# Cross-attention with residual, then a top-2 mixture-of-experts feed-forward layer

A Trainium2 kernel in raw Bass, and a series of changes to it. Each change is traced through the code, then its result is given.

The kernel first runs attention over 64 batch items as a software pipeline: `slots` gives the tensor, vector, scalar and pool engines the slots t = -4 to 64, with t = 4 to 59 inside a `Fori` loop and `j` as t modulo 4. In a slot the tensor engine computes scores, values, transposes and the projection into the PSUM banks `SB`, `QB` and `WB`; the scalar and vector engines drain those banks into SBUF buffers that are mostly doubled by `j % 2`, and the pool engine computes `rstd` and `xb`. A second phase runs the feed-forward layer over 16 groups of 4 items in chunks of 128 hidden columns. The sync engine loads the inputs other than `sel` and stores `X`. All order between engines comes from counting semaphores, whose expected values are mostly written as functions of the slot or group number.

## The inputs

The reference program's inputs, by name, type and shape:

~~~text
x: float32 [64, 128, 128]
ctx_768: float32 [64, 77, 96]
L0_xattn_w_q: float32 [128, 1024]
L0_xattn_w_kv: float32 [96, 2048]
L0_xattn_w_out: float32 [1024, 128]
L0_xattn_b_out: float32 [128]
L0_ffn_router_w: float32 [8, 128]
L0_ffn_w1: float32 [8, 176, 128]
L0_ffn_w2: float32 [8, 128, 176]
L0_ffn_w3: float32 [8, 176, 128]
L0_ffn_sw1: float32 [176, 128]
L0_ffn_sw2: float32 [128, 176]
L0_ffn_sw3: float32 [176, 128]
~~~

## The kernel

This version passes the check below.

~~~python
import numpy as np
import concourse.bass as bass
from concourse import mybir
from contextlib import ExitStack
NB, NQ, D = 64, 128, 128
NK, DC = 77, 96
H, DH = 16, 64
E, I, TOPK = 8, 176, 2
GB = 4
NG = NB // GB
HK = H * NK
KR = 96
FU = (E + 1) * I
FC = -(-FU // 128)
FP = FC * 128
SP = [(0, 6), (6, 12), (12, 16)]
OP = [(0, 6), (6, 11), (11, 16)]
GR = 16
EPS = 1e-5
VBOOST = 128.0
TINY = 2.0 ** -60
BIG = 3.0e38
def program(nc, x_d, ctx_d, ctxflat_d, wq_d, wk_d, wv_d, wo_d, bo_d, rw_d, w1_d, w3_d, w2_d, sel_d,
            ident_d, rank_d, out_d):
    F, R, HF, BF, U = (mybir.dt.float32, mybir.dt.float32r, mybir.dt.float16, mybir.dt.bfloat16,
                       mybir.dt.uint32)
    ACT, ALU, AX = mybir.ActivationFunctionType, mybir.AluOpType, mybir.AxisListType
    ds = bass.ds
    stack = ExitStack()
    with stack:
        def sb(name, shape, dt=F):
            return stack.enter_context(nc.sbuf_tensor(name, shape, dt))
        def bank(name):
            return stack.enter_context(nc.psum_tensor(name, [128, 512], F))
        def sem(name):
            return stack.enter_context(nc.semaphore(name))
        X = sb("X", [128, NB, D])
        ctx_raw = sb("ctx_raw", [DC, NB * NK])
        a_hi = sb("a_hi", [128, H * D], R)
        a_lo = sb("a_lo", [128, H * D], R)
        wv_hi = sb("wv_hi", [DC, H * DH], R)
        wv_lo = sb("wv_lo", [DC, H * DH], R)
        wo = sb("wo", [128, 8, D])
        G = sb("G", [128, 2 * GB, H, NK])
        cg_hi = sb("cg_hi", [DC, GB * NK], R)
        cg_lo = sb("cg_lo", [DC, GB * NK], R)
        cv_hi = sb("cv_hi", [DC, 2, NK], R)
        cv_lo = sb("cv_lo", [DC, 2, NK], R)
        xln = sb("xln", [128, 2, D])
        xT = sb("xT", [128, 2, NQ])
        P = sb("P", [128, 2, HK])
        pt_hi = sb("pt_hi", [128, 2, H * NQ], HF)
        pt_lo = sb("pt_lo", [128, 2, H * NQ], HF)
        v_hi = sb("v_hi", [KR, 2, H, DH + 1], HF)
        v_lo = sb("v_lo", [KR, 2, H, DH + 1], HF)
        O = sb("O", [128, 2, H * DH])
        OT = sb("OT", [128, 2, 8, NQ])
        xb = sb("xb", [128, 2, D])
        bo = sb("bo", [128, D])
        top = sb("top", [128, 2, H])
        rec = sb("rec", [128, 2, H])
        bn = sb("bn", [128, 6])
        mv = sb("mv", [128, 2, 2])
        ve = sb("ve", [128, 4])
        rstd = sb("rstd", [128, 2])
        half = sb("half", [128, 4])
        ident = sb("ident", [128, 128])
        w1_hi = sb("w1_hi", [128, FP], R)
        w1_lo = sb("w1_lo", [128, FP], R)
        w3_hi = sb("w3_hi", [128, FP], R)
        w3_lo = sb("w3_lo", [128, FP], R)
        rw = sb("rw", [128, E])
        rw_hi = sb("rw_hi", [128, E], R)
        rw_lo = sb("rw_lo", [128, E], R)
        sel = sb("sel", [128, FP], BF)
        amax = sb("amax", [128, 2])
        amall = sb("amall", [128, 2])
        sc = sb("sc", [128, 8])
        rank = sb("rank", [128, GB, E])
        wq_raw = O[0:DH, :, :].rearrange("p a n -> p (a n)")
        wk_raw = OT[0:DH, :, :, :].rearrange("p a c n -> p (a c n)")
        P_flat = P[:, :, :].rearrange("p a n -> p (a n)")
        wv_raw, wo_raw = P_flat[0:DC, 0:H * DH], P_flat[:, H * DH:2 * H * DH]
        w1_raw = pt_hi[:, :, :].rearrange("p a n -> p (a n)").bitcast(F)
        w3_raw = pt_lo[:, :, :].rearrange("p a n -> p (a n)").bitcast(F)
        G_flat = G[:, :, :, :].rearrange("p b h k -> p (b h k)")
        NF = NB * NK * DC // 128
        flat = G_flat[:, GB * HK:GB * HK + NF]
        w2 = P_flat[:, 0:FP].rearrange("p (c n) -> p c n", c=FC)
        NT = GB * NQ
        hid = G_flat[:, 0:FC * NT].rearrange("p (c n) -> p c n", c=FC)
        silu = G_flat[:, FC * NT:FC * NT + 2 * NT].rearrange("p (c n) -> p c n", c=2)
        gated = G_flat[:, (FC + 2) * NT:(FC + 4) * NT].rearrange("p (c n) -> p c n", c=2)
        x2T_hi, x2T_lo = a_hi, a_lo
        y2 = O[:, :, :].rearrange("p a n -> p (a n)")
        x2 = y2[:, 0:NT].rearrange("p (b n) -> p b n", b=GB)
        lgT = y2[0:E, NT:2 * NT]
        small = y2[:, 2 * NT:4 * NT]
        gate_rows = OT[:, 0, :, :].rearrange("p c n -> p (c n)")[:, 0:GB * 128]\
            .rearrange("p (b n) -> p b n", b=GB)
        gT = sb("gT", [128, 2 * NT], BF)
        SB = [bank(f"S{p}") for p in range(3)]
        QB = [bank(f"Q{p}") for p in range(2)]
        WB = [bank(f"W{p}") for p in range(3)]
        names = ("ld_x0 ld_x1 ld_x2 ld_ctx ld_ctx_rest ld_flat ld_qk ld_wv ld_wo ld_w1 ld_w3 ld_rw ld_id ld_sel ld_w2 ld_bo "
                 "ld_rank st_out amax_done amax_all scale_step wv_lo_done wo_done a_mm a_hi_done a_lo_done wv_hi_done "
                 "w1_hi_done w3_hi_done rw_hi_done w_lo_done half_set ones_set pt_zero "
                 "s_S s_V s_G s_O s_PT s_T s_out s_xT "
                 "a_G a_Vhi a_exp a_PThi a_T a_xT a_cg a_cv "
                 "d_max d_sub d_Vlo d_rec d_On d_PTlo d_res d_bn d_aggr d_xln d_cg d_cv p_ve p_rstd p_xb "
                 "b_x2T b_lgT b_lg b_gT b_a b_b b_g b_y "
                 "c_x2hi c_lgT c_gT c_silu v_x2lo v_bn v_aggr v_x2 v_gate v_step v_gated v_hid v_out q_rstd q_ve gt_zero").split()
        s = {n: sem(n) for n in names}
        FIRST, LOOP0, LOOP1, LAST = -4, 4, NB - GB, NB
        def on(t, lo, hi):
            return not isinstance(t, int) or lo <= t < hi
        def at_slot(t, *which):
            return isinstance(t, int) and t in which
        def wait(eng, name, value):
            if not isinstance(value, int) or value > 0:
                eng.wait_ge(s[name], value)
        def apart(eng):
            eng.nop(nofuse=True)
        def slots(eng, slot):
            for t in range(FIRST, LOOP0):
                slot(t, t % GB)
            with eng.Fori(1, LOOP1 // GB) as g:
                for j in range(GB):
                    slot(g * GB + j, j)
            for t in range(LOOP1, LAST + 1):
                slot(t, t % GB)
        def q_bank(j, c):
            return (5 * j + (0, 1, 3, 4)[c]) % 2
        def x_bank(j):
            return (5 * j + 2) % 2
        block = stack.enter_context(nc.Block())
        @block.sync
        def _(sp):
            sp.dma_start(wk_raw[:, 0:H * DC], wk_d).then_inc(s["ld_qk"], 16)
            sp.dma_start(wq_raw, wq_d).then_inc(s["ld_qk"], 16)
            sp.dma_start(ctx_raw[:, 0:GB * NK], ctx_d[:, 0:GB * NK]).then_inc(s["ld_ctx"], 16)
            sp.dma_start(ident[:, :], ident_d).then_inc(s["ld_id"], 16)
            sp.dma_start(X[:, 0:GB, :], x_d[:, 0:GB, :]).then_inc(s["ld_x0"], 16)
            sp.dma_start(flat, ctxflat_d).then_inc(s["ld_flat"], 16)
            sp.dma_start(wv_raw, wv_d).then_inc(s["ld_wv"], 16)
            sp.dma_start(wo_raw, wo_d).then_inc(s["ld_wo"], 16)
            sp.dma_start(bo[:, :], bo_d).then_inc(s["ld_bo"], 16)
            sp.dma_start(ctx_raw[:, GB * NK:], ctx_d[:, GB * NK:]).then_inc(s["ld_ctx_rest"], 16)
            sp.dma_start(w1_raw[:, 0:FP], w1_d).then_inc(s["ld_w1"], 16)
            sp.dma_start(w3_raw[:, 0:FP], w3_d).then_inc(s["ld_w3"], 16)
            sp.dma_start(rw[:, :], rw_d).then_inc(s["ld_rw"], 16)
            sp.dma_start(rank[:, :, :], rank_d).then_inc(s["ld_rank"], 16)
            sp.dma_start(X[:, GB:2 * GB, :], x_d[:, GB:2 * GB, :]).then_inc(s["ld_x1"], 16)
            sp.dma_start(X[:, 2 * GB:, :], x_d[:, 2 * GB:, :]).then_inc(s["ld_x2"], 16)
            sp.wait_ge(s["s_PT"], 4 * NB)
            sp.dma_start(w2, w2_d).then_inc(s["ld_w2"], 16)
            with sp.Fori(0, NG) as g:
                sp.wait_ge(s["v_out"], g + 1)
                sp.dma_start(out_d[:, ds(g * GB, GB), :], X[:, ds(g * GB, GB), :]).then_inc(s["st_out"], 16)
            sp.wait_ge(s["st_out"], 16 * NG)
        @block.gpsimd
        def _(pool):
            pool.dma_start(sel[:, :], sel_d).then_inc(s["ld_sel"], 16)
            pool.memset(half[:, :], -0.5).then_inc(s["half_set"], 1)
            for c in range(2):
                pool.wait_ge(s["amax_done"], c + 1)
                nc.gpsimd.partition_all_reduce(amall[:, c:c + 1], amax[:, c:c + 1], 128,
                                               bass.bass_isa.ReduceOp.max).then_inc(s["amax_all"], 1)
            pool.wait_ge(s["ld_bo"], 16)
            pool.wait_ge(s["half_set"], 1)
            def slot(t, j):
                if on(t, -2, NB - 2):
                    wait(pool, "d_aggr", t + 3)
                    apart(pool)
                    pool.tensor_scalar(ve[:, 0:1], mv[:, j % 2, 1:2], EPS, 1.0, ALU.add, ALU.mult).then_inc(s["p_ve"], 1)
                    pool.wait_ge(s["p_ve"], t + 3)
                    pool.tensor_tensor(rstd[:, j % 2:j % 2 + 1], ve[:, 0:1], half[:, 0:1], ALU.pow).then_inc(s["p_rstd"], 1)
                if on(t, 0, NB):
                    if isinstance(t, int):
                        pool.wait_ge(s[("ld_x0", "ld_x1", "ld_x2")[min(t // GB, 2)]], 16)
                    if at_slot(t, LOOP0 - 1):
                        pool.wait_ge(s["ld_x2"], 16)
                    wait(pool, "d_res", t - 1)
                    pool.tensor_tensor(xb[:, j % 2:j % 2 + 1, :], X[:, ds(t, 1), :], bo[:, :].rearrange("p (a n) -> p a n", a=1),
                                       ALU.add).then_inc(s["p_xb"], 1)
            slots(pool, slot)
            with pool.Fori(0, NG) as g:
                pool.wait_ge(s["v_aggr"], g + 1)
                apart(pool)
                pool.tensor_scalar(ve[:, 0:4], small[:, 1:2 * GB:2], EPS, 1.0, ALU.add, ALU.mult).then_inc(s["q_ve"], 1)
                pool.wait_ge(s["q_ve"], g + 1)
                pool.tensor_tensor(small[:, 8:8 + GB], ve[:, 0:4], half[:, :], ALU.pow).then_inc(s["q_rstd"], 1)
        @block.scalar
        def _(act):
            for q in range(4):
                act.wait_ge(s["a_mm"], q + 1)
                act.activation(a_hi[0:DC, q * 512:(q + 1) * 512], [*SB, QB[0]][q][0:DC, :], ACT.Copy,
                               scale=DH ** -0.5).then_inc(s["a_hi_done"], 1)
            def slot(t, j):
                if on(t, FIRST, NB - GB) and j == 0:
                    if isinstance(t, int):
                        act.wait_ge(s["ld_ctx" if t == FIRST else "ld_ctx_rest"], 16)
                    wait(act, "s_G", 4 * (t + 4))
                    apart(act)
                    act.activation(cg_hi[:, :], ctx_raw[:, ds((t + 4) * NK, GB * NK)], ACT.Copy).then_inc(s["a_cg"], 1)
                if on(t, -1, NB - 1):
                    wait(act, "s_V", 2 * t)
                    apart(act)
                    act.activation(cv_hi[:, (j + 1) % 2, :], ctx_raw[:, ds((t + 1) * NK, NK)], ACT.Copy).then_inc(s["a_cv"], 1)
                def v_high(k):
                    wait(act, "s_V", 2 * t + k + 1)
                    if k == 0:
                        wait(act, "s_O", 3 * (t - 1))
                    act.activation(v_hi[0:NK, j % 2, 8 * k:8 * k + 8, 0:DH],
                                   WB[k][0:NK, :].rearrange("p (h n) -> p h n", h=8), ACT.Copy).then_inc(s["a_Vhi"], 1)
                def exps(p):
                    lo, hi = SP[p]
                    wait(act, "d_sub", 3 * t + p + 1)
                    act.activation(P[:, j % 2, lo * NK:hi * NK], P[:, j % 2, lo * NK:hi * NK], ACT.Exp).then_inc(s["a_exp"], 1)
                def g_out(k):
                    wait(act, "s_G", 4 * (t + 4) + k + 1)
                    if k == 0 and j == 0:
                        wait(act, "s_S", 3 * t)
                    half_ = (t // GB + 1) % 2 if isinstance(t, int) else ((t + 4) // GB) % 2
                    apart(act)
                    act.activation(G[:, ds(half_ * GB, GB), 4 * j + k, :],
                                   WB[(2, 0, 1, 2)[k]][:, 0:GB * NK].rearrange("p (b n) -> p b n", b=GB),
                                   ACT.Copy).then_inc(s["a_G"], 1)
                def pt_high(c):
                    wait(act, "s_PT", 4 * t + c + 1)
                    if c == 0:
                        wait(act, "s_O", 3 * (t - 1))
                        if at_slot(t, 0, 1):
                            act.wait_ge(s["pt_zero"], 1)
                    act.activation(pt_hi[0:NK, j % 2, c * 512:(c + 1) * 512], QB[q_bank(j, c)][0:NK, :],
                                   ACT.Copy).then_inc(s["a_PThi"], 1)
                def oT(k):
                    wait(act, "s_T", 2 * (t - 1) + k + 1)
                    wait(act, "s_out", t - 2)
                    act.activation(OT[:, (j + 1) % 2, 4 * k:4 * k + 4, :],
                                   WB[k][:, :].rearrange("p (c n) -> p c n", c=4), ACT.Copy).then_inc(s["a_T"], 1)
                now, gon, old = on(t, 0, NB), on(t, FIRST, NB - GB), on(t, 1, NB + 1)
                if now:
                    v_high(0); exps(0); v_high(1); exps(1)
                if gon:
                    g_out(0)
                if now:
                    exps(2)
                if gon:
                    g_out(1)
                if now:
                    pt_high(0)
                if gon:
                    g_out(2)
                if now:
                    pt_high(1)
                if on(t, -1, NB - 1):
                    wait(act, "s_xT", t + 2)
                    wait(act, "s_S", 3 * t)
                    act.activation(xT[:, (j + 1) % 2, :], QB[x_bank(j)][:, 0:NQ], ACT.Copy).then_inc(s["a_xT"], 1)
                if gon:
                    g_out(3)
                if old:
                    oT(0); oT(1)
                if now:
                    pt_high(2); pt_high(3)
                if at_slot(t, FIRST):
                    act.wait_ge(s["scale_step"], 6)
                    act.wait_ge(s["ld_wv"], 16)
                    act.activation(wv_hi[:, :], wv_raw, ACT.Copy, scale=sc[0:DC, 4:5]).then_inc(s["wv_hi_done"], 1)
                    act.wait_ge(s["ld_wo"], 16)
                    act.activation(wo[:, :, :], wo_raw.rearrange("p (c n) -> p c n", c=8), ACT.Copy,
                                   scale=sc[:, 5:6]).then_inc(s["wo_done"], 1)
                    for w, (hi, raw) in {"w1": (w1_hi, w1_raw), "w3": (w3_hi, w3_raw)}.items():
                        act.wait_ge(s["ld_" + w], 16)
                        act.activation(hi[:, :], raw[:, 0:FP], ACT.Copy).then_inc(s[w + "_hi_done"], 1)
                    act.wait_ge(s["ld_rw"], 16)
                    act.activation(rw_hi[:, :], rw[:, :], ACT.Copy).then_inc(s["rw_hi_done"], 1)
            slots(act, slot)
            def x2_high(g):
                act.wait_ge(s["b_x2T"], g + 1)
                wait(act, "b_b", FC * (g - 1))
                apart(act)
                act.activation(x2T_hi[:, ds(g % 2 * NT, NT)], QB[1][:, :], ACT.Copy).then_inc(s["c_x2hi"], 1)
            def logits_out(g):
                act.wait_ge(s["b_lgT"], g + 1)
                act.activation(lgT, QB[1][0:E, :], ACT.Copy).then_inc(s["c_lgT"], 1)
            def gates_out(g):
                act.wait_ge(s["b_gT"], g + 1)
                apart(act)
                act.activation(gT[:, ds(g % 2 * NT, NT)], QB[1][:, :], ACT.Copy).then_inc(s["c_gT"], 1)
            def chunk(g, c):
                act.wait_ge(s["b_a"], FC * g + c + 1)
                wait(act, "v_gated", FC * g + max(c - 1, 0))
                act.activation(silu[:, c % 2, :], SB[c % 2][:, :], ACT.Silu).then_inc(s["c_silu"], 1)
            def group(g, more):
                for c in range(FC):
                    chunk(g, c)
                    if more and c == 3:
                        x2_high(g + 1)
                    if more and c == 5:
                        logits_out(g + 1)
                    if more and c == 11:
                        gates_out(g + 1)
            act.wait_ge(s["s_S"], 3 * NB)
            x2_high(0)
            logits_out(0)
            gates_out(0)
            group(0, True)
            with act.Fori(1, NG - 1) as g:
                group(g, True)
            group(NG - 1, False)
        @block.vector
        def _(dve):
            dve.wait_ge(s["ld_flat"], 16)
            dve.tensor_reduce(amax[:, 0:1], flat, AX.X, ALU.max, apply_absolute_value=True).then_inc(s["amax_done"], 1)
            dve.memset(amax[:, 1:2], 0.0).then_inc(s["scale_step"], 1)
            dve.wait_ge(s["scale_step"], 1)
            dve.wait_ge(s["ld_wv"], 16)
            dve.tensor_reduce(amax[0:DC, 1:2], wv_raw, AX.X, ALU.max, apply_absolute_value=True).then_inc(s["amax_done"], 1)
            for q in range(4):
                dve.wait_ge(s["a_hi_done"], q + 1)
                dve.scalar_tensor_tensor(a_lo[0:DC, q * 512:(q + 1) * 512], [*SB, QB[0]][q][0:DC, :], DH ** -0.5,
                                         a_hi[0:DC, q * 512:(q + 1) * 512].bitcast(F), ALU.mult,
                                         ALU.subtract).then_inc(s["a_lo_done"], 1)
            dve.wait_ge(s["amax_all"], 2)
            dve.tensor_scalar(sc[:, 0:2], amall[:, :], TINY, None, ALU.max).then_inc(s["scale_step"], 1)
            dve.wait_ge(s["scale_step"], 2)
            dve.tensor_scalar(sc[:, 2:4].bitcast(U), sc[:, 0:2].bitcast(U), 0x7F800000, None,
                              ALU.bitwise_and).then_inc(s["scale_step"], 1)
            dve.wait_ge(s["scale_step"], 3)
            dve.tensor_scalar(sc[:, 5:6], sc[:, 2:3], sc[:, 3:4], 1.0 / VBOOST, ALU.mult, ALU.mult).then_inc(s["scale_step"], 1)
            dve.reciprocal(sc[:, 6:8], sc[:, 2:4]).then_inc(s["scale_step"], 1)
            dve.wait_ge(s["scale_step"], 5)
            dve.tensor_scalar(sc[:, 4:5], sc[:, 6:7], sc[:, 7:8], VBOOST, ALU.mult, ALU.mult).then_inc(s["scale_step"], 1)
            dve.memset(v_lo[:, :, :, :], 0.0).then_inc(s["ones_set"], 1)
            dve.memset(v_hi[:, :, :, :], 1.0).then_inc(s["ones_set"], 1)
            def slot(t, j):
                if on(t, FIRST, NB - GB) and j == 0:
                    wait(dve, "a_cg", t // GB + 2 if isinstance(t, int) else (t + 8) // GB)
                    dve.tensor_tensor(cg_lo[:, :], ctx_raw[:, ds((t + 4) * NK, GB * NK)], cg_hi[:, :].bitcast(F),
                                      ALU.subtract).then_inc(s["d_cg"], 1)
                if on(t, -1, NB - 1):
                    wait(dve, "a_cv", t + 2)
                    dve.tensor_tensor(cv_lo[:, (j + 1) % 2, :], ctx_raw[:, ds((t + 1) * NK, NK)],
                                      cv_hi[:, (j + 1) % 2, :].bitcast(F), ALU.subtract).then_inc(s["d_cv"], 1)
                    wait(dve, "p_rstd", t + 2)
                    wait(dve, "s_xT", t)
                    k = (j + 1) % 2
                    dve.tensor_scalar(xln[:, k:k + 1, :], X[:, ds(t + 1, 1), :], mv[:, k, 0:1], rstd[:, k:k + 1],
                                      ALU.subtract, ALU.mult).then_inc(s["d_xln"], 1)
                def piece_max(p):
                    lo, hi = SP[p]
                    wait(dve, "s_S", 3 * t + p + 1)
                    dve.tensor_reduce(top[:, j % 2, lo:hi], SB[p][:, 0:(hi - lo) * NK].rearrange("p (h k) -> p h k", k=NK),
                                      AX.X, ALU.max).then_inc(s["d_max"], 1)
                def piece_sub(p):
                    lo, hi = SP[p]
                    wait(dve, "d_max", 3 * t + p + 1)
                    if p == 0:
                        wait(dve, "s_PT", 4 * (t - 1))
                        if at_slot(t, 0, 1):
                            dve.wait_ge(s["wv_lo_done"], 1)
                            dve.wait_ge(s["wo_done"], 1)
                    dve.tensor_tensor(P[:, j % 2, lo * NK:hi * NK].rearrange("p (h k) -> p h k", k=NK),
                                      SB[p][:, 0:(hi - lo) * NK].rearrange("p (h k) -> p h k", k=NK),
                                      top[:, j % 2, lo:hi].unsqueeze(2).broadcast_to([128, hi - lo, NK]),
                                      ALU.subtract).then_inc(s["d_sub"], 1)
                def v_low(k):
                    wait(dve, "a_Vhi", 2 * t + k + 1)
                    dve.tensor_tensor(v_lo[0:NK, j % 2, 8 * k:8 * k + 8, 0:DH],
                                      WB[k][0:NK, :].rearrange("p (h n) -> p h n", h=8),
                                      v_hi[0:NK, j % 2, 8 * k:8 * k + 8, 0:DH], ALU.subtract).then_inc(s["d_Vlo"], 1)
                def piece(p):
                    lo, hi = OP[p]
                    return SB[p][:, 0:(hi - lo) * (DH + 1)].rearrange("p (h n) -> p h n", n=DH + 1)
                def sums(p):
                    lo, hi = OP[p]
                    wait(dve, "s_O", 3 * (t - 1) + p + 1)
                    dve.reciprocal(rec[:, (j + 1) % 2, lo:hi].unsqueeze(2), piece(p)[:, :, DH:DH + 1]).then_inc(s["d_rec"], 1)
                def normed(p):
                    lo, hi = OP[p]
                    wait(dve, "d_rec", 3 * (t - 1) + p + 1)
                    wait(dve, "s_T", 2 * (t - 2))
                    dve.tensor_tensor(O[:, (j + 1) % 2, lo * DH:hi * DH].rearrange("p (h n) -> p h n", n=DH),
                                      piece(p)[:, :, 0:DH],
                                      rec[:, (j + 1) % 2, lo:hi].unsqueeze(2).broadcast_to([128, hi - lo, DH]),
                                      ALU.mult).then_inc(s["d_On"], 1)
                def pt_low(c):
                    wait(dve, "a_PThi", 4 * t + c + 1)
                    dve.tensor_tensor(pt_lo[0:NK, j % 2, c * 512:(c + 1) * 512], QB[q_bank(j, c)][0:NK, :],
                                      pt_hi[0:NK, j % 2, c * 512:(c + 1) * 512], ALU.subtract).then_inc(s["d_PTlo"], 1)
                if on(t, 0, NB):
                    piece_max(0); piece_max(1); piece_sub(0); piece_max(2); piece_sub(1); piece_sub(2)
                    v_low(0); v_low(1)
                if on(t, 1, NB + 1):
                    sums(0); sums(1); normed(0); sums(2); normed(1); normed(2)
                if on(t, 0, NB):
                    pt_low(0); pt_low(1); pt_low(2); pt_low(3)
                if on(t, -2, NB - 2):
                    if isinstance(t, int):
                        dve.wait_ge(s[("ld_x0", "ld_x1", "ld_x2")[min((t + 2) // GB, 2)]], 16)
                    if at_slot(t, LOOP0 - 1):
                        dve.wait_ge(s["ld_x2"], 16)
                    dve.bn_stats(bn[:, :], X[:, ds(t + 2, 1), :].rearrange("p a n -> p (a n)")).then_inc(s["d_bn"], 1)
                    dve.wait_ge(s["d_bn"], t + 3)
                    apart(dve)
                    dve.bn_aggr(mv[:, j % 2, :], bn[:, :]).then_inc(s["d_aggr"], 1)
                if on(t, 1, NB + 1):
                    wait(dve, "s_out", t)
                    wait(dve, "p_xb", t)
                    dve.tensor_tensor(X[:, ds(t - 1, 1), :], WB[2][:, 0:D].rearrange("p (a n) -> p a n", a=1),
                                      xb[:, (j + 1) % 2:(j + 1) % 2 + 1, :], ALU.add).then_inc(s["d_res"], 1)
                if at_slot(t, FIRST):
                    dve.wait_ge(s["wv_hi_done"], 1)
                    dve.scalar_tensor_tensor(wv_lo[:, :], wv_raw, sc[0:DC, 4:5], wv_hi[:, :].bitcast(F), ALU.mult,
                                             ALU.subtract).then_inc(s["wv_lo_done"], 1)
                    for w, hi, lo, raw in (("w1", w1_hi, w1_lo, w1_raw), ("w3", w3_hi, w3_lo, w3_raw)):
                        dve.wait_ge(s[w + "_hi_done"], 1)
                        dve.tensor_tensor(lo[:, :], raw[:, 0:FP], hi[:, :].bitcast(F), ALU.subtract).then_inc(s["w_lo_done"], 1)
                    dve.wait_ge(s["rw_hi_done"], 1)
                    dve.tensor_tensor(rw_lo[:, :], rw[:, :], rw_hi[:, :].bitcast(F), ALU.subtract).then_inc(s["w_lo_done"], 1)
                    dve.wait_ge(s["w_lo_done"], 3)
                    dve.memset(pt_hi[64:KR, :, :], 0.0)
                    dve.memset(pt_lo[64:KR, :, :], 0.0).then_inc(s["pt_zero"], 1)
            slots(dve, slot)
            steps = []
            def step(ins, g):
                ins.then_inc(s["v_step"], 1)
                steps.append(1)
                dve.wait_ge(s["v_step"], g * STEPS + len(steps))
            STEPS = 16
            def norm(g):
                wait(dve, "b_x2T", g)
                for i in range(GB):
                    dve.bn_stats(small[:, 16 + 6 * i:22 + 6 * i],
                                 X[:, ds(g * GB + i, 1), :].rearrange("p a n -> p (a n)")).then_inc(s["v_bn"], 1)
                dve.wait_ge(s["v_bn"], GB * (g + 1))
                apart(dve)
                for i in range(GB):
                    last = dve.bn_aggr(small[:, 2 * i:2 * i + 2], small[:, 16 + 6 * i:22 + 6 * i])
                last.then_inc(s["v_aggr"], 1)
                dve.wait_ge(s["v_aggr"], g + 1)
                dve.wait_ge(s["q_rstd"], g + 1)
                for i in range(GB):
                    last = dve.tensor_scalar(x2[:, i:i + 1, :], X[:, ds(g * GB + i, 1), :], small[:, 2 * i:2 * i + 1],
                                             small[:, 8 + i:9 + i], ALU.subtract, ALU.mult)
                last.then_inc(s["v_x2"], 1)
            def x2_low(g):
                dve.wait_ge(s["c_x2hi"], g + 1)
                dve.tensor_tensor(x2T_lo[:, ds(g % 2 * NT, NT)], QB[1][:, :], x2T_hi[:, ds(g % 2 * NT, NT)].bitcast(F),
                                  ALU.subtract).then_inc(s["v_x2lo"], 1)
            def gates(g):
                steps.clear()
                dve.wait_ge(s["b_lg"], g + 1)
                at = [64 + 32 * i for i in range(8)]
                tile = lambda n: small[:, at[n]:at[n] + GB * E].rearrange("p (b e) -> p b e", e=E)
                one = lambda n: small[:, 48 + 4 * n:52 + 4 * n]
                wide = lambda n: one(n).unsqueeze(2).broadcast_to([128, GB, E])
                lg, eq, pick, pick2, rest = tile(0), tile(1), tile(2), tile(3), tile(4)
                step(dve.tensor_copy(lg, QB[1][:, 0:GB * E].rearrange("p (b e) -> p b e", e=E)), g)
                def largest(of, into):
                    step(dve.tensor_reduce(one(0), of, AX.X, ALU.max), g)
                    step(dve.tensor_tensor(eq, of, wide(0), ALU.is_equal), g)
                    step(dve.tensor_tensor(eq, eq, rank[:, :, :], ALU.mult), g)
                    step(dve.tensor_reduce(one(1), eq, AX.X, ALU.max), g)
                    step(dve.tensor_tensor(into, eq, wide(1), ALU.is_equal), g)
                largest(lg, pick)
                step(dve.scalar_tensor_tensor(rest, pick, -BIG, lg, ALU.mult, ALU.add), g)
                largest(rest, pick2)
                step(dve.tensor_tensor(pick, pick, pick2, ALU.add), g)
                step(dve.tensor_tensor(pick, pick, lg, ALU.mult), g)
                wait(dve, "b_gT", g)
                part, down = tile(5), tile(6)
                hi, mid, lo = (gate_rows[:, :, GR * n:GR * n + E] for n in range(3))
                bf = small[:, at[7]:at[7] + GB * E // 2].bitcast(BF).rearrange("p (b e) -> p b e", e=E)
                step(dve.tensor_copy(bf, pick), g)
                step(dve.tensor_copy(hi, bf), g)
                assert len(steps) == STEPS
                dve.tensor_tensor(part, pick, hi, ALU.subtract).then_inc(s["v_gate"], 1)
                dve.wait_ge(s["v_gate"], 5 * g + 1)
                dve.tensor_copy(bf, part).then_inc(s["v_gate"], 1)
                dve.wait_ge(s["v_gate"], 5 * g + 2)
                dve.tensor_copy(mid, bf).then_inc(s["v_gate"], 1)
                dve.wait_ge(s["v_gate"], 5 * g + 3)
                dve.tensor_tensor(down, part, mid, ALU.subtract).then_inc(s["v_gate"], 1)
                dve.wait_ge(s["v_gate"], 5 * g + 4)
                dve.tensor_copy(lo, down).then_inc(s["v_gate"], 1)
            def chunk(g, c):
                dve.wait_ge(s["c_silu"], FC * g + c + 1)
                dve.wait_ge(s["b_g"], FC * g + c + 1)
                dve.tensor_tensor(gated[:, c % 2, :], WB[c % 2][:, :], silu[:, c % 2, :], ALU.mult).then_inc(s["v_gated"], 1)
                dve.wait_ge(s["v_gated"], FC * g + c + 1)
                dve.wait_ge(s["b_b"], FC * g + c + 1)
                wait(dve, "b_y", FC * (g - 1) + c + 1)
                dve.tensor_tensor(hid[:, c, :], (SB[2], QB[0])[c % 2][:, :], gated[:, c % 2, :], ALU.mult).then_inc(s["v_hid"], 1)
            def group(g, more):
                for c in range(FC):
                    chunk(g, c)
                    if more and c == 1:
                        norm(g + 1)
                    if more and c == 3:
                        x2_low(g + 1)
                    if more and c == 8:
                        gates(g + 1)
                    if c == 0:
                        if not isinstance(g, int) or g > 0:
                            result(g - 1)
            def result(g):
                dve.wait_ge(s["b_y"], FC * (g + 1))
                dve.tensor_tensor(X[:, ds(g * GB, GB), :], WB[2][:, :].rearrange("p (b n) -> p b n", b=GB),
                                  X[:, ds(g * GB, GB), :], ALU.add).then_inc(s["v_out"], 1)
            dve.wait_ge(s["s_out"], NB)
            dve.memset(gate_rows, 0.0).then_inc(s["gt_zero"], 1)
            dve.wait_ge(s["gt_zero"], 1)
            dve.memset(gate_rows[:, :, E:E + 1], 1.0).then_inc(s["gt_zero"], 1)
            dve.wait_ge(s["ld_rank"], 16)
            dve.wait_ge(s["d_res"], NB)
            norm(0)
            x2_low(0)
            dve.wait_ge(s["gt_zero"], 2)
            gates(0)
            group(0, True)
            with dve.Fori(1, NG - 1) as g:
                group(g, True)
            group(NG - 1, False)
            result(NG - 1)
        @block.tensor
        def _(pe):
            pe.wait_ge(s["ld_qk"], 32)
            for q in range(4):
                for i in range(4):
                    h = 4 * q + i
                    last = pe.matmul([*SB, QB[0]][q][0:DC, i * D:(i + 1) * D], wk_raw[:, h * DC:(h + 1) * DC],
                                     wq_raw[:, h * D:(h + 1) * D], start=True, stop=True)
                last.then_inc(s["a_mm"], 1)
            pe.wait_ge(s["a_lo_done"], 4)
            pe.wait_ge(s["ld_id"], 16)
            def three(out, w_hi, w_lo, m_hi, m_lo):
                pe.matmul(out, w_hi, m_hi, start=True, stop=False)
                pe.matmul(out, w_hi, m_lo, start=False, stop=False)
                return pe.matmul(out, w_lo, m_hi, start=False, stop=True)
            def slot(t, j):
                def scores():
                    wait(pe, "a_xT", t + 1)
                    wait(pe, "a_G", 4 * (t - j) + 16)
                    half_ = (t // GB) % 2 if isinstance(t, int) else (t // GB) % 2
                    for p, (lo, hi) in enumerate(SP):
                        wait(pe, "d_On", 3 * (t - 2) + p + 1)
                        pe.matmul(SB[p][:, 0:(hi - lo) * NK], xT[:, j % 2, :],
                                  G_flat[:, ds((half_ * GB + j) * HK + lo * NK, (hi - lo) * NK)],
                                  start=True, stop=True).then_inc(s["s_S"], 1)
                def values(k):
                    wait(pe, "d_cv", t + 1)
                    wait(pe, "a_T", 2 * (t - 2) + k + 1)
                    if at_slot(t, 0):
                        pe.wait_ge(s["wv_lo_done"], 1)
                        pe.wait_ge(s["a_G"], 16)
                    cols = slice(k * 512, (k + 1) * 512)
                    three(WB[k][0:NK, :], cv_hi[:, j % 2, :], cv_lo[:, j % 2, :], wv_hi[:, cols],
                          wv_lo[:, cols]).then_inc(s["s_V"], 1)
                def g_piece(k):
                    if k == 0:
                        wait(pe, "d_cg", t // GB + 2 if isinstance(t, int) else (t + 8) // GB)
                        wait(pe, "d_res", t - 1)
                        wait(pe, "a_G", 4 * (t + 4))
                    elif k < 3:
                        if on(t, 0, NB):
                            wait(pe, "d_Vlo", 2 * t + k)
                    else:
                        wait(pe, "a_G", 4 * (t + 4) + 1)
                    h = 4 * j + k
                    three(WB[(2, 0, 1, 2)[k]][:, 0:GB * NK], a_hi[0:DC, h * D:(h + 1) * D], a_lo[0:DC, h * D:(h + 1) * D],
                          cg_hi[:, :], cg_lo[:, :]).then_inc(s["s_G"], 1)
                def pv(p):
                    lo, hi = OP[p]
                    b = (j + 1) % 2
                    if on(t, 0, NB):
                        wait(pe, "d_sub", 3 * t + p + 1)
                    else:
                        wait(pe, "d_On", 3 * (t - 2) + p + 1)
                    if p == 0:
                        wait(pe, "d_PTlo", 4 * t)
                        wait(pe, "d_Vlo", 2 * t)
                        if at_slot(t, 1):
                            pe.wait_ge(s["ones_set"], 2)
                    for i, h in enumerate(range(lo, hi)):
                        out = SB[p][:, i * (DH + 1):(i + 1) * (DH + 1)]
                        ph, pl = (w[0:KR, b, h * NQ:(h + 1) * NQ] for w in (pt_hi, pt_lo))
                        pe.matmul(out, ph, v_hi[:, b, h, :], start=True, stop=False)
                        pe.matmul(out, ph, v_lo[:, b, h, :], start=False, stop=False)
                        last = pe.matmul(out, pl, v_hi[:, b, h, :], start=False, stop=True)
                    last.then_inc(s["s_O"], 1)
                def p_turn(c):
                    wait(pe, "a_exp", 3 * t + (1, 2, 2, 3)[c])
                    if c < 3:
                        wait(pe, "d_PTlo", 4 * t + (-1, 0, 2)[c])
                    elif on(t, -1, NB - 1):
                        wait(pe, "a_xT", t + 2)
                    else:
                        wait(pe, "d_PTlo", 4 * t + 1)
                    for i in range(4):
                        h = 4 * c + i
                        last = pe.transpose(QB[q_bank(j, c)][0:NK, i * NQ:(i + 1) * NQ],
                                            P[:, j % 2, h * NK:(h + 1) * NK], ident[:, :])
                    last.then_inc(s["s_PT"], 1)
                def o_turn(k):
                    wait(pe, "d_On", 3 * (t - 1) + k + 2)
                    if on(t, FIRST, NB - GB):
                        wait(pe, "a_G", 4 * (t + 4) + k + 2)
                    elif on(t, 0, NB):
                        wait(pe, "d_Vlo", 2 * t + k + 1)
                    else:
                        wait(pe, "a_T", 2 * (t - 2) + k + 1)
                    for i in range(4):
                        c = 4 * k + i
                        last = pe.transpose(WB[k][:, i * NQ:(i + 1) * NQ], O[:, (j + 1) % 2, c * 128:(c + 1) * 128], ident[:, :])
                    last.then_inc(s["s_T"], 1)
                def project():
                    wait(pe, "a_T", 2 * t)
                    if on(t, FIRST, NB - GB):
                        wait(pe, "a_G", 4 * (t + 4) + 4)
                    else:
                        wait(pe, "d_res", t - 1)
                    if at_slot(t, 1):
                        pe.wait_ge(s["wo_done"], 1)
                    for c in range(8):
                        last = pe.matmul(WB[2][:, 0:D], OT[:, (j + 1) % 2, c, :], wo[:, c, :], start=(c == 0), stop=(c == 7))
                    last.then_inc(s["s_out"], 1)
                now, gon, old = on(t, 0, NB), on(t, FIRST, NB - GB), on(t, 1, NB + 1)
                if now:
                    scores(); values(0); values(1)
                if gon:
                    g_piece(0)
                if old:
                    pv(0); pv(1); pv(2)
                if gon:
                    g_piece(1)
                if now:
                    p_turn(0)
                if gon:
                    g_piece(2)
                if now:
                    p_turn(1)
                if on(t, -1, NB - 1):
                    wait(pe, "d_xln", t + 2)
                    wait(pe, "d_PTlo", 4 * t + 1)
                    pe.transpose(QB[x_bank(j)][:, 0:NQ], xln[:, (j + 1) % 2, :], ident[:, :]).then_inc(s["s_xT"], 1)
                if gon:
                    g_piece(3)
                if old:
                    o_turn(0); o_turn(1)
                if now:
                    p_turn(2); p_turn(3)
                if old:
                    project()
            slots(pe, slot)
            def x2_turn(g):
                pe.wait_ge(s["v_x2"], g + 1)
                wait(pe, "c_gT", g)
                for i in range(GB):
                    last = pe.transpose(QB[1][:, i * NQ:(i + 1) * NQ], x2[:, i, :], ident[:, :])
                last.then_inc(s["b_x2T"], 1)
            def logits(g):
                pe.wait_ge(s["v_x2lo"], g + 1)
                at = ds(g % 2 * NT, NT)
                three(QB[1][0:E, :], rw_hi[:, :], rw_lo[:, :], x2T_hi[:, at], x2T_lo[:, at]).then_inc(s["b_lgT"], 1)
            def logits_turn(g):
                pe.wait_ge(s["c_lgT"], g + 1)
                apart(pe)
                for i in range(GB):
                    last = pe.transpose(QB[1][:, i * E:(i + 1) * E], lgT[:, i * NQ:(i + 1) * NQ], ident[0:E, 0:E])
                last.then_inc(s["b_lg"], 1)
            def gates_turn(g):
                pe.wait_ge(s["v_gate"], 5 * g + 5)
                for i in range(GB):
                    last = pe.transpose(QB[1][:, i * NQ:(i + 1) * NQ], gate_rows[:, i, :], ident[:, :])
                last.then_inc(s["b_gT"], 1)
            def up(g, c):
                at, cols = ds(g % 2 * NT, NT), slice(c * 128, (c + 1) * 128)
                before = FC * g + max(c - 1, 0)
                wait(pe, "c_silu", before)
                three(SB[c % 2][:, :], w1_hi[:, cols], w1_lo[:, cols], x2T_hi[:, at], x2T_lo[:, at]).then_inc(s["b_a"], 1)
                if c == 0:
                    pe.wait_ge(s["c_gT"], g + 1)
                wait(pe, "v_gated", before)
                pe.matmul(WB[c % 2][:, :], sel[:, cols], gT[:, at], start=True, stop=True).then_inc(s["b_g"], 1)
                wait(pe, "v_hid", before)
                three((SB[2], QB[0])[c % 2][:, :], w3_hi[:, cols], w3_lo[:, cols], x2T_hi[:, at], x2T_lo[:, at]).then_inc(s["b_b"], 1)
            def down(g, c):
                pe.wait_ge(s["v_hid"], FC * g + c + 1)
                if c == 0:
                    wait(pe, "v_out", g)
                for i in range(GB):
                    last = pe.matmul(WB[2][:, i * D:(i + 1) * D], hid[:, c, i * NQ:(i + 1) * NQ], w2[:, c, :],
                                     start=(c == 0 and i == 0), stop=(c == FC - 1), skip_group_check=True)
                last.then_inc(s["b_y"], 1)
            def group(g, more):
                for c in range(FC):
                    up(g, c)
                    if c >= 2:
                        down(g, c - 2)
                    if more and c == 3:
                        x2_turn(g + 1)
                    if more and c == 5:
                        logits(g + 1)
                    if more and c == 7:
                        logits_turn(g + 1)
                    if more and c == 11:
                        gates_turn(g + 1)
                down(g, FC - 2)
                down(g, FC - 1)
            pe.wait_ge(s["w_lo_done"], 3)
            pe.wait_ge(s["ld_sel"], 16)
            pe.wait_ge(s["ld_w2"], 16)
            pe.wait_ge(s["d_PTlo"], 4 * NB)
            pe.wait_ge(s["a_T"], 2 * NB)
            pe.wait_ge(s["d_On"], 3 * NB)
            pe.wait_ge(s["d_res"], NB)
            x2_turn(0)
            logits(0)
            logits_turn(0)
            gates_turn(0)
            group(0, True)
            with pe.Fori(1, NG - 1) as g:
                group(g, True)
            group(NG - 1, False)
def kernel(x, ctx_768, L0_xattn_w_q, L0_xattn_w_kv, L0_xattn_w_out, L0_xattn_b_out, L0_ffn_router_w,
           L0_ffn_w1, L0_ffn_w2, L0_ffn_w3, L0_ffn_sw1, L0_ffn_sw2, L0_ffn_sw3):
    import concourse.bacc as bacc
    from concourse.bass_utils import run_bass_kernel_spmd
    f = np.float32
    x, ctx = np.asarray(x), np.asarray(ctx_768)
    wq, wkv, wout, bout = (np.asarray(a) for a in (L0_xattn_w_q, L0_xattn_w_kv, L0_xattn_w_out, L0_xattn_b_out))
    w1, w2, w3 = (np.asarray(a) for a in (L0_ffn_w1, L0_ffn_w2, L0_ffn_w3))
    sw1, sw2, sw3 = (np.asarray(a) for a in (L0_ffn_sw1, L0_ffn_sw2, L0_ffn_sw3))
    inner = H * DH
    pad = np.zeros((FP - FU, D), f)
    sel = np.zeros((128, FP), f)
    for part in range(3):
        for e in range(E + 1):
            if e < E or part == 0:
                sel[part * GR + e, e * I:(e + 1) * I] = 1.0
    rank = np.broadcast_to(np.arange(E, 0, -1, dtype=f), (128, GB, E))
    arrays = {
        "x": x.transpose(1, 0, 2),
        "ctxT": ctx.transpose(2, 0, 1).reshape(DC, NB * NK),
        "ctx_flat": ctx.reshape(128, -1),
        "wqT": wq.reshape(D, H, DH).transpose(2, 1, 0).reshape(DH, H * D),
        "wkT": wkv[:, :inner].reshape(DC, H, DH).transpose(2, 1, 0).reshape(DH, H * DC),
        "wv": wkv[:, inner:],
        "wo": wout.reshape(8, 128, D).transpose(1, 0, 2).reshape(128, 8 * D),
        "bo": np.broadcast_to(bout, (128, D)),
        "rwT": np.asarray(L0_ffn_router_w).T,
        "w1T": np.concatenate([w1.reshape(E * I, D), sw1, pad]).T,
        "w3T": np.concatenate([w3.reshape(E * I, D), sw3, pad]).T,
        "w2": np.concatenate([w2.transpose(0, 2, 1).reshape(E * I, D), sw2.T, pad]).reshape(FC, 128, D).transpose(1, 0, 2),
        "sel": sel, "ident": np.eye(128, dtype=f), "rank": rank,
    }
    arrays = {n: np.ascontiguousarray(a) for n, a in arrays.items()}
    nc = bacc.Bacc("TRN2", target_bir_lowering=False, num_devices=1)
    ins = [nc.dram_tensor(n + "_in", a.shape, mybir.dt.from_np(a.dtype), kind="ExternalInput").ap() for n, a in arrays.items()]
    out = nc.dram_tensor("y_out", (128, NB, D), mybir.dt.float32, kind="ExternalOutput").ap()
    program(nc, *ins, out)
    got = run_bass_kernel_spmd(nc, [{n + "_in": a for n, a in arrays.items()}], core_ids=[0])
    return got.results[0]["y_out"].transpose(1, 0, 2)
~~~

## The check

Each version is built for the chip and then run in the instruction-level simulator with its race detector on. The run must end, and the outputs must be finite and agree with the reference within bounds. A version can fail by a data race (a PSUM bank conflict among them), a semaphore race, a deadlock, NaN or inf, wrong values, a read of memory that it has not written, or a refusal by the build. The simulator fills memory that was never written with NaN and refuses most reads of bytes that still belong to an earlier tile.

## Change 1, to the kernel above

~~~diff
--- before.py
+++ after.py
@@ -129,10 +129,6 @@
                     slot(g * GB + j, j)
             for t in range(LOOP1, LAST + 1):
                 slot(t, t % GB)
-        def q_bank(j, c):
-            return (5 * j + (0, 1, 3, 4)[c]) % 2
-        def x_bank(j):
-            return (5 * j + 2) % 2
         block = stack.enter_context(nc.Block())
         @block.sync
         def _(sp):
@@ -178,8 +174,6 @@
                 if on(t, 0, NB):
                     if isinstance(t, int):
                         pool.wait_ge(s[("ld_x0", "ld_x1", "ld_x2")[min(t // GB, 2)]], 16)
-                    if at_slot(t, LOOP0 - 1):
-                        pool.wait_ge(s["ld_x2"], 16)
                     wait(pool, "d_res", t - 1)
                     pool.tensor_tensor(xb[:, j % 2:j % 2 + 1, :], X[:, ds(t, 1), :], bo[:, :].rearrange("p (a n) -> p a n", a=1),
                                        ALU.add).then_inc(s["p_xb"], 1)
@@ -232,7 +226,7 @@
                         wait(act, "s_O", 3 * (t - 1))
                         if at_slot(t, 0, 1):
                             act.wait_ge(s["pt_zero"], 1)
-                    act.activation(pt_hi[0:NK, j % 2, c * 512:(c + 1) * 512], QB[q_bank(j, c)][0:NK, :],
+                    act.activation(pt_hi[0:NK, j % 2, c * 512:(c + 1) * 512], QB[(5 * j + c) % 2][0:NK, :],
                                    ACT.Copy).then_inc(s["a_PThi"], 1)
                 def oT(k):
                     wait(act, "s_T", 2 * (t - 1) + k + 1)
@@ -254,16 +248,16 @@
                     g_out(2)
                 if now:
                     pt_high(1)
-                if on(t, -1, NB - 1):
-                    wait(act, "s_xT", t + 2)
-                    wait(act, "s_S", 3 * t)
-                    act.activation(xT[:, (j + 1) % 2, :], QB[x_bank(j)][:, 0:NQ], ACT.Copy).then_inc(s["a_xT"], 1)
                 if gon:
                     g_out(3)
                 if old:
                     oT(0); oT(1)
                 if now:
                     pt_high(2); pt_high(3)
+                if on(t, -1, NB - 1):
+                    wait(act, "s_xT", t + 2)
+                    wait(act, "s_S", 3 * t)
+                    act.activation(xT[:, (j + 1) % 2, :], QB[(5 * j + 4) % 2][:, 0:NQ], ACT.Copy).then_inc(s["a_xT"], 1)
                 if at_slot(t, FIRST):
                     act.wait_ge(s["scale_step"], 6)
                     act.wait_ge(s["ld_wv"], 16)
@@ -388,7 +382,7 @@
                                       ALU.mult).then_inc(s["d_On"], 1)
                 def pt_low(c):
                     wait(dve, "a_PThi", 4 * t + c + 1)
-                    dve.tensor_tensor(pt_lo[0:NK, j % 2, c * 512:(c + 1) * 512], QB[q_bank(j, c)][0:NK, :],
+                    dve.tensor_tensor(pt_lo[0:NK, j % 2, c * 512:(c + 1) * 512], QB[(5 * j + c) % 2][0:NK, :],
                                       pt_hi[0:NK, j % 2, c * 512:(c + 1) * 512], ALU.subtract).then_inc(s["d_PTlo"], 1)
                 if on(t, 0, NB):
                     piece_max(0); piece_max(1); piece_sub(0); piece_max(2); piece_sub(1); piece_sub(2)
@@ -396,7 +390,7 @@
                 if on(t, 1, NB + 1):
                     sums(0); sums(1); normed(0); sums(2); normed(1); normed(2)
                 if on(t, 0, NB):
-                    pt_low(0); pt_low(1); pt_low(2); pt_low(3)
+                    pt_low(0); pt_low(1); pt_low(2)
                 if on(t, -2, NB - 2):
                     if isinstance(t, int):
                         dve.wait_ge(s[("ld_x0", "ld_x1", "ld_x2")[min((t + 2) // GB, 2)]], 16)
@@ -411,6 +405,8 @@
                     wait(dve, "p_xb", t)
                     dve.tensor_tensor(X[:, ds(t - 1, 1), :], WB[2][:, 0:D].rearrange("p (a n) -> p a n", a=1),
                                       xb[:, (j + 1) % 2:(j + 1) % 2 + 1, :], ALU.add).then_inc(s["d_res"], 1)
+                if on(t, 0, NB):
+                    pt_low(3)
                 if at_slot(t, FIRST):
                     dve.wait_ge(s["wv_hi_done"], 1)
                     dve.scalar_tensor_tensor(wv_lo[:, :], wv_raw, sc[0:DC, 4:5], wv_hi[:, :].bitcast(F), ALU.mult,
@@ -593,15 +589,15 @@
                     last.then_inc(s["s_O"], 1)
                 def p_turn(c):
                     wait(pe, "a_exp", 3 * t + (1, 2, 2, 3)[c])
-                    if c < 3:
-                        wait(pe, "d_PTlo", 4 * t + (-1, 0, 2)[c])
-                    elif on(t, -1, NB - 1):
-                        wait(pe, "a_xT", t + 2)
+                    if c == 0:
+                        wait(pe, "d_PTlo", 4 * t)
+                    elif c == 1:
+                        wait(pe, "a_xT", t + 1)
                     else:
-                        wait(pe, "d_PTlo", 4 * t + 1)
+                        wait(pe, "d_PTlo", 4 * t + c - 1)
                     for i in range(4):
                         h = 4 * c + i
-                        last = pe.transpose(QB[q_bank(j, c)][0:NK, i * NQ:(i + 1) * NQ],
+                        last = pe.transpose(QB[(5 * j + c) % 2][0:NK, i * NQ:(i + 1) * NQ],
                                             P[:, j % 2, h * NK:(h + 1) * NK], ident[:, :])
                     last.then_inc(s["s_PT"], 1)
                 def o_turn(k):
@@ -642,18 +638,20 @@
                     g_piece(2)
                 if now:
                     p_turn(1)
-                if on(t, -1, NB - 1):
-                    wait(pe, "d_xln", t + 2)
-                    wait(pe, "d_PTlo", 4 * t + 1)
-                    pe.transpose(QB[x_bank(j)][:, 0:NQ], xln[:, (j + 1) % 2, :], ident[:, :]).then_inc(s["s_xT"], 1)
                 if gon:
                     g_piece(3)
                 if old:
                     o_turn(0); o_turn(1)
                 if now:
-                    p_turn(2); p_turn(3)
+                    p_turn(2)
                 if old:
                     project()
+                if now:
+                    p_turn(3)
+                if on(t, -1, NB - 1):
+                    wait(pe, "d_xln", t + 2)
+                    wait(pe, "d_PTlo", 4 * t + 3)
+                    pe.transpose(QB[(5 * j + 4) % 2][:, 0:NQ], xln[:, (j + 1) % 2, :], ident[:, :]).then_inc(s["s_xT"], 1)
             slots(pe, slot)
             def x2_turn(g):
                 pe.wait_ge(s["v_x2"], g + 1)
~~~

The change moves the `xln` transpose and its copy into `xT` to the end of a slot, gives the `QB` banks a plain five-step rotation with new waits, issues `project` and `pt_low(3)` in a new order, and drops a `ld_x2` wait on the pool engine. Two things are to be checked: whether each `QB` bank is drained before its next write, and whether `ld_x2` precedes the pool's `X` reads.

In slot t the `QB` writes are `p_turn(0)` to `p_turn(3)`, then the `xln` transpose, at index `(5 * j + c) % 2` with c = 0 to 4. Five is odd and four slots make twenty writes, so the banks alternate strictly, and each write must follow the drain of the write two places back. `p_turn(0)` follows the earlier slot's `p_turn(3)` and waits for `d_PTlo` at 4t. `p_turn(1)` follows the earlier slot's transpose and waits for `a_xT` at t + 1. The last three wait for `d_PTlo` at 4t + 1, 4t + 2 and 4t + 3. Each `pt_low` waits for its `pt_high`, so both readers are done.

`pt_low(3)` stands behind the residual add, which needs `project`; `project` itself waits on no `pt_low` of its slot, and `p_turn(2)` ahead of it needs none later than `pt_low(0)`, which stands ahead of the add, so no circle forms.

The pool reads columns from 8 on in slots t >= 8. Every loop slot first waits for `d_aggr` at t + 3, which is 7 in slot 4. The vector engine supplies that count after its own `ld_x2` wait in slot 3. Slots 60 to 63 wait on `ld_x2` directly.

Verdict: it passes the check.

Result: the version passed the check.

## Change 2, on top of change 1

~~~diff
--- before.py
+++ after.py
@@ -102,7 +102,7 @@
         SB = [bank(f"S{p}") for p in range(3)]
         QB = [bank(f"Q{p}") for p in range(2)]
         WB = [bank(f"W{p}") for p in range(3)]
-        names = ("ld_x0 ld_x1 ld_x2 ld_ctx ld_ctx_rest ld_flat ld_qk ld_wv ld_wo ld_w1 ld_w3 ld_rw ld_id ld_sel ld_w2 ld_bo "
+        names = ("ld_x0 ld_x1 ld_x2 ld_ctx ld_flat ld_qk ld_wv ld_wo ld_w1 ld_w3 ld_rw ld_id ld_sel ld_w2 ld_bo "
                  "ld_rank st_out amax_done amax_all scale_step wv_lo_done wo_done a_mm a_hi_done a_lo_done wv_hi_done "
                  "w1_hi_done w3_hi_done rw_hi_done w_lo_done half_set ones_set pt_zero "
                  "s_S s_V s_G s_O s_PT s_T s_out s_xT "
@@ -120,7 +120,7 @@
             if not isinstance(value, int) or value > 0:
                 eng.wait_ge(s[name], value)
         def apart(eng):
-            eng.nop(nofuse=True)
+            eng.wait_ge(s["ld_id"], 16)
         def slots(eng, slot):
             for t in range(FIRST, LOOP0):
                 slot(t, t % GB)
@@ -141,7 +141,7 @@
             sp.dma_start(wv_raw, wv_d).then_inc(s["ld_wv"], 16)
             sp.dma_start(wo_raw, wo_d).then_inc(s["ld_wo"], 16)
             sp.dma_start(bo[:, :], bo_d).then_inc(s["ld_bo"], 16)
-            sp.dma_start(ctx_raw[:, GB * NK:], ctx_d[:, GB * NK:]).then_inc(s["ld_ctx_rest"], 16)
+            sp.dma_start(ctx_raw[:, GB * NK:], ctx_d[:, GB * NK:]).then_inc(s["ld_ctx"], 16)
             sp.dma_start(w1_raw[:, 0:FP], w1_d).then_inc(s["ld_w1"], 16)
             sp.dma_start(w3_raw[:, 0:FP], w3_d).then_inc(s["ld_w3"], 16)
             sp.dma_start(rw[:, :], rw_d).then_inc(s["ld_rw"], 16)
@@ -166,8 +166,8 @@
             pool.wait_ge(s["half_set"], 1)
             def slot(t, j):
                 if on(t, -2, NB - 2):
+                    apart(pool)
                     wait(pool, "d_aggr", t + 3)
-                    apart(pool)
                     pool.tensor_scalar(ve[:, 0:1], mv[:, j % 2, 1:2], EPS, 1.0, ALU.add, ALU.mult).then_inc(s["p_ve"], 1)
                     pool.wait_ge(s["p_ve"], t + 3)
                     pool.tensor_tensor(rstd[:, j % 2:j % 2 + 1], ve[:, 0:1], half[:, 0:1], ALU.pow).then_inc(s["p_rstd"], 1)
@@ -179,8 +179,8 @@
                                        ALU.add).then_inc(s["p_xb"], 1)
             slots(pool, slot)
             with pool.Fori(0, NG) as g:
+                apart(pool)
                 pool.wait_ge(s["v_aggr"], g + 1)
-                apart(pool)
                 pool.tensor_scalar(ve[:, 0:4], small[:, 1:2 * GB:2], EPS, 1.0, ALU.add, ALU.mult).then_inc(s["q_ve"], 1)
                 pool.wait_ge(s["q_ve"], g + 1)
                 pool.tensor_tensor(small[:, 8:8 + GB], ve[:, 0:4], half[:, :], ALU.pow).then_inc(s["q_rstd"], 1)
@@ -193,13 +193,13 @@
             def slot(t, j):
                 if on(t, FIRST, NB - GB) and j == 0:
                     if isinstance(t, int):
-                        act.wait_ge(s["ld_ctx" if t == FIRST else "ld_ctx_rest"], 16)
+                        apart(act)
+                        act.wait_ge(s["ld_ctx"], 16 if t == FIRST else 32)
                     wait(act, "s_G", 4 * (t + 4))
-                    apart(act)
                     act.activation(cg_hi[:, :], ctx_raw[:, ds((t + 4) * NK, GB * NK)], ACT.Copy).then_inc(s["a_cg"], 1)
                 if on(t, -1, NB - 1):
+                    apart(act)
                     wait(act, "s_V", 2 * t)
-                    apart(act)
                     act.activation(cv_hi[:, (j + 1) % 2, :], ctx_raw[:, ds((t + 1) * NK, NK)], ACT.Copy).then_inc(s["a_cv"], 1)
                 def v_high(k):
                     wait(act, "s_V", 2 * t + k + 1)
@@ -212,11 +212,11 @@
                     wait(act, "d_sub", 3 * t + p + 1)
                     act.activation(P[:, j % 2, lo * NK:hi * NK], P[:, j % 2, lo * NK:hi * NK], ACT.Exp).then_inc(s["a_exp"], 1)
                 def g_out(k):
+                    apart(act)
                     wait(act, "s_G", 4 * (t + 4) + k + 1)
                     if k == 0 and j == 0:
                         wait(act, "s_S", 3 * t)
                     half_ = (t // GB + 1) % 2 if isinstance(t, int) else ((t + 4) // GB) % 2
-                    apart(act)
                     act.activation(G[:, ds(half_ * GB, GB), 4 * j + k, :],
                                    WB[(2, 0, 1, 2)[k]][:, 0:GB * NK].rearrange("p (b n) -> p b n", b=GB),
                                    ACT.Copy).then_inc(s["a_G"], 1)
@@ -272,16 +272,16 @@
                     act.activation(rw_hi[:, :], rw[:, :], ACT.Copy).then_inc(s["rw_hi_done"], 1)
             slots(act, slot)
             def x2_high(g):
+                apart(act)
                 act.wait_ge(s["b_x2T"], g + 1)
                 wait(act, "b_b", FC * (g - 1))
-                apart(act)
                 act.activation(x2T_hi[:, ds(g % 2 * NT, NT)], QB[1][:, :], ACT.Copy).then_inc(s["c_x2hi"], 1)
             def logits_out(g):
                 act.wait_ge(s["b_lgT"], g + 1)
                 act.activation(lgT, QB[1][0:E, :], ACT.Copy).then_inc(s["c_lgT"], 1)
             def gates_out(g):
+                apart(act)
                 act.wait_ge(s["b_gT"], g + 1)
-                apart(act)
                 act.activation(gT[:, ds(g % 2 * NT, NT)], QB[1][:, :], ACT.Copy).then_inc(s["c_gT"], 1)
             def chunk(g, c):
                 act.wait_ge(s["b_a"], FC * g + c + 1)
~~~

The change counts both context loads on `ld_ctx`, drops `ld_ctx_rest`, and turns `apart` from a `nop` into a wait on `ld_id`, placed ahead of other waits in most callers. Two things are to be checked: whether `ld_ctx` at 16 proves that the first columns of `ctx_raw` have landed, and whether the new `apart` keeps waits and instructions separated wherever the `nop` was needed.

On the sync queue the first `ctx_raw` load stands directly ahead of the `ident` load, with the second `ctx_raw` load six loads later. In slot -4 the scalar engine runs `apart(act)` before waiting for `ld_ctx` at 16. The loads span 96 and 128 partitions, so both use all 16 DMA engines. The Trainium skill's "DMA: Bandwidth & Descriptors" says rings are consumed in order and a semaphore increment lands only after every earlier write of that engine. `ld_id` at 16 therefore proves that the first load and its own 16 increments have landed, whatever the second load has added. Slot 0 reads from column 308 on and waits for 32, the full sum of both loads.

The `nop` ordered no data: the skill's "PSUM — Partial Sum Buffer" states that it waits only for earlier dispatch. Each waiting line, such as `wait(pool, "d_aggr", t + 3)`, still precedes the instruction it guards. The vector and tensor callers get two waits in a row, a form `v_high` already has. `ld_id` stays at 16 and its load waits on nothing, so the added wait always passes.

Verdict: it passes the check.

Result: the version passed the check.

## Change 3, to the kernel above

~~~diff
--- before.py
+++ after.py
@@ -175,13 +175,14 @@
                     pool.tensor_scalar(ve[:, 0:1], mv[:, j % 2, 1:2], EPS, 1.0, ALU.add, ALU.mult).then_inc(s["p_ve"], 1)
                     pool.wait_ge(s["p_ve"], t + 3)
                     pool.tensor_tensor(rstd[:, j % 2:j % 2 + 1], ve[:, 0:1], half[:, 0:1], ALU.pow).then_inc(s["p_rstd"], 1)
-                if on(t, 0, NB):
+                if on(t, 1, NB + 1):
                     if isinstance(t, int):
-                        pool.wait_ge(s[("ld_x0", "ld_x1", "ld_x2")[min(t // GB, 2)]], 16)
+                        pool.wait_ge(s[("ld_x0", "ld_x1", "ld_x2")[min((t - 1) // GB, 2)]], 16)
                     if at_slot(t, LOOP0 - 1):
                         pool.wait_ge(s["ld_x2"], 16)
-                    wait(pool, "d_res", t - 1)
-                    pool.tensor_tensor(xb[:, j % 2:j % 2 + 1, :], X[:, ds(t, 1), :], bo[:, :].rearrange("p (a n) -> p a n", a=1),
+                    wait(pool, "d_res", t - 2)
+                    k = (j + 1) % 2
+                    pool.tensor_tensor(xb[:, k:k + 1, :], X[:, ds(t - 1, 1), :], bo[:, :].rearrange("p (a n) -> p a n", a=1),
                                        ALU.add).then_inc(s["p_xb"], 1)
             slots(pool, slot)
             with pool.Fori(0, NG) as g:
~~~

The change has the pool engine compute each `xb` one slot later, from `X` at `t - 1`, with the buffer half, load waits and `d_res` wait shifted to match. Two things are to be checked: whether `p_xb` at `t` still covers the `xb` half that the residual add reads in slot `t`, and whether `d_res` at `t - 2` covers the last read of the half being overwritten.

In slot t the pool now writes `xb` half `(j + 1) % 2` from column t - 1, and the first such slot is 1, so that write brings `p_xb` to t. The residual add of slot t waits for `p_xb` at t and reads the same half for the same column. Slot 64 is run and admitted by `on(t, 1, NB + 1)`, so `p_xb` ends at 64, the add's last demand. On the vector queue `bn_aggr` of slot t, which the pool awaits through `d_aggr` at t + 3, stands ahead of that add, so neither engine waits on the other in a circle.

The half overwritten in slot t was last read by the add of slot t - 2, whose increment brings `d_res` to t - 2. That is the awaited count.

Slots 1 to 3 read columns 0 to 2 behind `ld_x0`. Loop slots 5 to 8 read columns 4 to 7 after `d_aggr` at 7 or more, which follows the vector engine's `ld_x1` wait in slot 2. Columns from 8 on follow the pool's own `ld_x2` wait in slot 3.

Verdict: it passes the check.

Result: the version passed the check.

## Change 4, on top of change 1

~~~diff
--- before.py
+++ after.py
@@ -394,8 +394,6 @@
                 if on(t, -2, NB - 2):
                     if isinstance(t, int):
                         dve.wait_ge(s[("ld_x0", "ld_x1", "ld_x2")[min((t + 2) // GB, 2)]], 16)
-                    if at_slot(t, LOOP0 - 1):
-                        dve.wait_ge(s["ld_x2"], 16)
                     dve.bn_stats(bn[:, :], X[:, ds(t + 2, 1), :].rearrange("p a n -> p (a n)")).then_inc(s["d_bn"], 1)
                     dve.wait_ge(s["d_bn"], t + 3)
                     apart(dve)
~~~

The change removes the vector engine's wait on `ld_x2` in slot `LOOP0 - 1`, ahead of `bn_stats`. Two things are to be checked: whether some remaining wait orders the `ld_x2` load before `bn_stats` reads `X` from column `2 * GB` on inside the `Fori` loop, and whether the pool engine's reads of those columns for `xb` are still ordered after that load.

`bn_stats` in slot t reads column t + 2 of `X`. The vector engine's waits on the `X` loads exist only where t is an integer: slots -2 to 1 wait on `ld_x0`, slots 2 and 3 on `ld_x1`, and slots 60 and 61 on `ld_x2`. Inside the `Fori` loop no load is awaited. Loop slots 4 and 5 read columns 6 and 7, which `ld_x1` covers. Slot 6 reads column 8 = `2 * GB`, the first column of the `ld_x2` load. The pool could lend an order through `p_rstd` or `p_xb`, but in the version it starts from the pool's integer slots before the loop name only `ld_x0`. No wait on `ld_x2` precedes this read on any engine, so the DMA's write of `X` and the read of `bn_stats` are unordered. A chip could read bytes that have not landed.

The pool's `xb` reads of column 8 on inside the loop had rested on `d_aggr`, which carried the removed wait. Inside the loop they are now unordered too, but start only in slot 8. The `bn_stats` read of slot 6 is met first.

Verdict: it fails with a data race.

Result: the version failed with a data race.

~~~text
RaceCondition: Single-core race (core 0)
READ(X) without proper synchronization with prior op WRITE(X) that updates ld_x2 to 16, but this READ only waited on ld_x2 >= 0. The prior op is SDMA packets on HWDGE queue of SP (qSPDynamicHW) engines 0,1,2,3,4,5,6,7,8,9,10,11,12,13,14,15 (#15 on engine 0).
Prior Instruction I-67 :  SP DMACopy out=[dt.float32@X_set+1024:[[8192, 128], [1, 7168]]] in=[dt.float32@x_in_set+1024:[[8192, 128], [1, 7168]]] queue=qSPDynamicHW mode=Copy oob_is_err=True cce_op=AluOpType.bypass single_packet=False ant_dge_precooked=True  update:S[ld_x2]+=16
Current Instruction I-1869 : DVE BNStats out=[dt.float32@bn_set:[[6, 128], [1, 6]]] in=[dt.float32@X_set:R[DVE_tmp_1874][[8192, 128], [1, 128]]]  update:S[d_bn]++1
~~~
